# Order of the software-pipelined steps on VectorE, ScalarE and TensorE in the stage that prepares the recurrence inputs

A Trainium2 kernel in raw Bass, reviewed for correctness before it was run.

## The reference

~~~python
import numpy as np
import jax
import jax.numpy as jnp
def _softmax(x, axis=-1):
    return jax.nn.softmax(x, axis=axis)
def _gelu(x):
    return jax.nn.gelu(x, approximate=True)
def _silu(x):
    return jax.nn.silu(x)
def _sigmoid(x):
    return jax.nn.sigmoid(x)
def _layernorm(x, axis=-1, eps=1e-05):
    m = jnp.mean(x, axis=axis, keepdims=True)
    v = jnp.var(x, axis=axis, keepdims=True)
    return (x - m) / jnp.sqrt(v + eps)
def _scatter_add(tgt, idx, src, axis=0):
    return tgt.at[idx].add(src)
def _segment_sum(src, seg, n):
    return jax.ops.segment_sum(src, seg, n)
kernel_name = 'mk_lm_tower_d1_tok_ids1024_r4_8096b7'
def setup_inputs(seed: int=0):
    np.random.seed(seed)
    _w = jnp.asarray
    def _rec_inputs():
        import jax
        import jax.numpy as jnp
        _rk = jax.random.key(seed)
        x = jax.random.randint(jax.random.fold_in(_rk, 1), (32, 128), 0, 64, jnp.int32)
        return x
    x = _rec_inputs()
    def _L0_tok_setup():
        import jax, jax.numpy as jnp
        import numpy as np
        B, S, E, C, H = (8, 256, 256, 64, 16)
        LN_EPS = 1e-05
        key = jax.random.key(seed)
        ks = jax.random.split(key, 12)
        sc = 0.02
        return {'input_seq': jax.random.randint(ks[0], (B, S), 0, C, dtype=jnp.int64), 'emb_W': jax.random.normal(ks[1], (E, C), jnp.float32) * sc, 'emb_b': jax.random.normal(ks[2], (E,), jnp.float32) * sc, 'Wq': jax.random.normal(ks[3], (E, E), jnp.float32) * sc, 'bq': jax.random.normal(ks[4], (E,), jnp.float32) * sc, 'Wk': jax.random.normal(ks[5], (E, E), jnp.float32) * sc, 'bk': jax.random.normal(ks[6], (E,), jnp.float32) * sc, 'Wv': jax.random.normal(ks[7], (E, E), jnp.float32) * sc, 'bv': jax.random.normal(ks[8], (E,), jnp.float32) * sc, 'Wo': jax.random.normal(ks[9], (E, E), jnp.float32) * sc, 'bo': jax.random.normal(ks[10], (E,), jnp.float32) * sc}
    _L0_tok_all = _L0_tok_setup()
    _L0_tok_in = {k: v for k, v in _L0_tok_all.items() if k in ('emb_W', 'emb_b', 'Wq', 'bq', 'Wk', 'bk', 'Wv', 'bv', 'Wo', 'bo')}
    del _L0_tok_all
    def _L0_attn_setup():
        import jax, jax.numpy as jnp
        import numpy as np
        B, S, HID, NH = (8, 1024, 256, 16)
        D = HID // NH
        LN_EPS = 1e-05
        def _l2norm(a):
            n = jnp.sqrt(jnp.sum(a * a, axis=-1, keepdims=True))
            return a / jnp.maximum(n, 1e-12)
        key = jax.random.key(seed)
        ks = jax.random.split(key, 8)
        s = 0.02
        x = jax.random.normal(ks[0], (B, S, HID), jnp.float32)
        Wq = jax.random.normal(ks[1], (HID, NH * D), jnp.float32) * s
        Wk = jax.random.normal(ks[2], (HID, NH * D), jnp.float32) * s
        Wv = jax.random.normal(ks[3], (HID, NH * D), jnp.float32) * s
        Wbeta = jax.random.normal(ks[4], (HID, NH), jnp.float32) * s
        Wg = jax.random.normal(ks[5], (HID, NH * D), jnp.float32) * s
        Wout = jax.random.normal(ks[6], (NH * D, HID), jnp.float32) * s
        ln_g = jnp.ones((NH * D,), jnp.float32)
        ln_b = jnp.zeros((NH * D,), jnp.float32)
        return {'x': x, 'Wq': Wq, 'Wk': Wk, 'Wv': Wv, 'Wbeta': Wbeta, 'Wg': Wg, 'Wout': Wout, 'ln_g': ln_g, 'ln_b': ln_b}
    _L0_attn_all = _L0_attn_setup()
    _L0_attn_in = {k: v for k, v in _L0_attn_all.items() if k in ('Wq', 'Wk', 'Wv', 'Wbeta', 'Wg', 'Wout', 'ln_g', 'ln_b')}
    del _L0_attn_all
    def _L0_ffn_setup():
        import jax, jax.numpy as jnp
        import numpy as np
        B, S, D, E, H, K = (64, 512, 256, 32, 1024, 8)
        key = jax.random.key(seed)
        k0, k1, k2, k3 = jax.random.split(key, 4)
        x = jax.random.normal(k0, (B, S, D), jnp.float32)
        gate_w = jax.random.normal(k1, (E, D), jnp.float32) * (1.0 / np.sqrt(D))
        gate_b = jnp.zeros((E,), jnp.float32)
        w1 = jax.random.normal(k2, (E, D + 1, H), jnp.float32) * (1.0 / np.sqrt(D + 1))
        w2 = jax.random.normal(k3, (E, H + 1, D), jnp.float32) * (1.0 / np.sqrt(H + 1))
        return {'x': x, 'gate_w': gate_w, 'gate_b': gate_b, 'w1': w1, 'w2': w2}
    _L0_ffn_all = _L0_ffn_setup()
    _L0_ffn_in = {k: v for k, v in _L0_ffn_all.items() if k in ('gate_w', 'gate_b', 'w1', 'w2')}
    del _L0_ffn_all
    return {'x': x, 'L0_tok_emb_W': _L0_tok_in['emb_W'], 'L0_tok_emb_b': _L0_tok_in['emb_b'], 'L0_tok_Wq': _L0_tok_in['Wq'], 'L0_tok_bq': _L0_tok_in['bq'], 'L0_tok_Wk': _L0_tok_in['Wk'], 'L0_tok_bk': _L0_tok_in['bk'], 'L0_tok_Wv': _L0_tok_in['Wv'], 'L0_tok_bv': _L0_tok_in['bv'], 'L0_tok_Wo': _L0_tok_in['Wo'], 'L0_tok_bo': _L0_tok_in['bo'], 'L0_attn_Wq': _L0_attn_in['Wq'], 'L0_attn_Wk': _L0_attn_in['Wk'], 'L0_attn_Wv': _L0_attn_in['Wv'], 'L0_attn_Wbeta': _L0_attn_in['Wbeta'], 'L0_attn_Wg': _L0_attn_in['Wg'], 'L0_attn_Wout': _L0_attn_in['Wout'], 'L0_attn_ln_g': _L0_attn_in['ln_g'], 'L0_attn_ln_b': _L0_attn_in['ln_b'], 'L0_ffn_gate_w': _L0_ffn_in['gate_w'], 'L0_ffn_gate_b': _L0_ffn_in['gate_b'], 'L0_ffn_w1': _L0_ffn_in['w1'], 'L0_ffn_w2': _L0_ffn_in['w2']}
def reference(x, L0_tok_emb_W, L0_tok_emb_b, L0_tok_Wq, L0_tok_bq, L0_tok_Wk, L0_tok_bk, L0_tok_Wv, L0_tok_bv, L0_tok_Wo, L0_tok_bo, L0_attn_Wq, L0_attn_Wk, L0_attn_Wv, L0_attn_Wbeta, L0_attn_Wg, L0_attn_Wout, L0_attn_ln_g, L0_attn_ln_b, L0_ffn_gate_w, L0_ffn_gate_b, L0_ffn_w1, L0_ffn_w2):
    import jax
    import jax.numpy as jnp
    def _L0_tok_ref(input_seq, emb_W, emb_b, Wq, bq, Wk, bk, Wv, bv, Wo, bo):
        import jax, jax.numpy as jnp
        import numpy as np
        B, S, E, C, H = (8, 256, 256, 64, 16)
        LN_EPS = 1e-05
        emb = emb_W.T[input_seq] + emb_b
        b, s, e = emb.shape
        d = e // H
        q = (emb @ Wq.T + bq).reshape(b, s, H, d)
        k = (emb @ Wk.T + bk).reshape(b, s, H, d)
        v = (emb @ Wv.T + bv).reshape(b, s, H, d)
        scores = jnp.einsum('bqhd,bkhd->bhqk', q, k) / jnp.sqrt(jnp.float32(d))
        probs = jax.nn.softmax(scores, axis=-1)
        ctx = jnp.einsum('bhqk,bkhd->bqhd', probs, v).reshape(b, s, e)
        attn_out = ctx @ Wo.T + bo
        y = attn_out + emb
        mu = jnp.mean(y, axis=(1, 2), keepdims=True)
        var = jnp.var(y, axis=(1, 2), keepdims=True)
        return (y - mu) / jnp.sqrt(var + LN_EPS)
    def _L0_attn_ref(x, Wq, Wk, Wv, Wbeta, Wg, Wout, ln_g, ln_b):
        import jax, jax.numpy as jnp
        import numpy as np
        B, S, HID, NH = (8, 1024, 256, 16)
        D = HID // NH
        LN_EPS = 1e-05
        def _l2norm(a):
            n = jnp.sqrt(jnp.sum(a * a, axis=-1, keepdims=True))
            return a / jnp.maximum(n, 1e-12)
        b, s, _ = x.shape
        nh = Wbeta.shape[1]
        d = Wq.shape[1] // nh
        q = _l2norm((x @ Wq).reshape(b, s, nh, d))
        k = _l2norm((x @ Wk).reshape(b, s, nh, d))
        v = (x @ Wv).reshape(b, s, nh, d)
        beta = jax.nn.sigmoid(x @ Wbeta)
        qT = jnp.moveaxis(q, 1, 0)
        kT = jnp.moveaxis(k, 1, 0)
        vT = jnp.moveaxis(v, 1, 0)
        bT = jnp.moveaxis(beta, 1, 0)
        state0 = jnp.zeros((b, nh, d, d), x.dtype)
        def step(state, inp):
            qt, kt, vt, bt = inp
            kk = kt[..., :, None] * kt[..., None, :]
            bb = bt[..., None, None]
            state = state * (1.0 - bb * kk) + bb * (vt[..., :, None] * kt[..., None, :])
            out_t = jnp.einsum('bhij,bhj->bhi', state, qt)
            return (state, out_t)
        _, outs = jax.lax.scan(step, state0, (qT, kT, vT, bT))
        out = jnp.moveaxis(outs, 0, 1).reshape(b, s, nh * d)
        mu = jnp.mean(out, axis=-1, keepdims=True)
        var = jnp.mean((out - mu) ** 2, axis=-1, keepdims=True)
        out = (out - mu) / jnp.sqrt(var + LN_EPS) * ln_g + ln_b
        out = out * jax.nn.silu(x @ Wg)
        return out @ Wout
    def _L0_ffn_ref(x, gate_w, gate_b, w1, w2):
        import jax, jax.numpy as jnp
        import numpy as np
        B, S, D, E, H, K = (64, 512, 256, 32, 1024, 8)
        b, s, d = x.shape
        logits = jnp.einsum('bsd,ed->bse', x, gate_w) + gate_b
        probs = jax.nn.softmax(logits, axis=-2)
        vals_t, idx_t = jax.lax.top_k(probs.transpose(0, 2, 1), K)
        vals = vals_t.transpose(0, 2, 1)
        idx = idx_t.transpose(0, 2, 1)
        flat_idx = idx.reshape(b, K * E)
        tok = jnp.take_along_axis(x, flat_idx[:, :, None], axis=1)
        tok = tok.reshape(b, K, E, d)
        merged = jnp.einsum('bked,bke->bed', tok, vals)
        ones = jnp.ones(merged.shape[:-1] + (1,), merged.dtype)
        h = jnp.einsum('bei,eih->beh', jnp.concatenate([merged, ones], -1), w1)
        h = jax.nn.gelu(h, approximate=False)
        o = jnp.einsum('bej,ejo->beo', jnp.concatenate([h, ones], -1), w2)
        out_tok = jnp.einsum('beo,bke->bkeo', o, vals).reshape(b, K * E, d)
        out = jnp.zeros_like(x).at[jnp.arange(b)[:, None], flat_idx].add(out_tok)
        return out
    h = _L0_tok_ref(x, L0_tok_emb_W, L0_tok_emb_b, L0_tok_Wq, L0_tok_bq, L0_tok_Wk, L0_tok_bk, L0_tok_Wv, L0_tok_bv, L0_tok_Wo, L0_tok_bo)
    h = h + _L0_attn_ref(_layernorm(h, axis=-1), L0_attn_Wq, L0_attn_Wk, L0_attn_Wv, L0_attn_Wbeta, L0_attn_Wg, L0_attn_Wout, L0_attn_ln_g, L0_attn_ln_b)
    h = h + _L0_ffn_ref(_layernorm(h, axis=-1), L0_ffn_gate_w, L0_ffn_gate_b, L0_ffn_w1, L0_ffn_w2)
    return h
_drawn_inputs = setup_inputs
def setup_inputs(seed=0):
    import zlib
    import numpy as np
    out = dict(_drawn_inputs(seed))
    spreads = {'L0_attn_ln_g': (1.0, 0.6), 'L0_attn_ln_b': (0.0, 0.8), 'L0_ffn_gate_b': (0.0, 2.0)}
    factors = {'L0_tok_Wq': 200.0,
     'L0_tok_bq': 200.0,
     'L0_tok_Wk': 200.0,
     'L0_tok_bk': 200.0,
     'L0_ffn_gate_w': 8.0,
     'L0_ffn_w1': 8.0,
     'L0_ffn_w2': 8.0}
    for name, (base, spread) in spreads.items():
        noise = np.random.default_rng([zlib.crc32(name.encode()), seed]).standard_normal(out[name].shape)
        drawn = base * np.exp(spread * noise) if base else spread * noise
        out[name] = jnp.asarray(drawn.astype(out[name].dtype))
    for name, factor in factors.items():
        out[name] = (out[name] * factor).astype(out[name].dtype)
    return out
~~~

## The kernel before

This version deadlocked:

~~~text
DeadlockException: Deadlock detected!
simulate(): machine quiescent with 5 timeline(s) still parked — deadlock:
  core 0 I-1045: parked on SemWait { wait: SyncWait { sync_type: semaphore, id: 149, ant_name: Some("x_ok0"), wait_mode: sem_ge_reg, wait_value: None, wait_reg: Some("PE_tmp_1041") }, receive_overhead_ns: 12 }
  core 0 I-1109: parked on SemWait { wait: SyncWait { sync_type: semaphore, id: 97, ant_name: Some("barrier_Pool_Activation_PE_DVE_SP_release"), wait_mode: sem_ge_imm, wait_value: Some(1), wait_reg: None }, receive_overhead_ns: 0 }
  core 0 I-711: parked on SemWait { wait: SyncWait { sync_type: semaphore, id: 165, ant_name: Some("nm_ok0"), wait_mode: sem_ge_reg, wait_value: None, wait_reg: Some("Pool_tmp_707") }, receive_overhead_ns: 8 }
  core 0 I-761: parked on SemWait { wait: SyncWait { sync_type: semaphore, id: 159, ant_name: Some("sq_ok0"), wait_mode: sem_ge_reg, wait_value: None, wait_reg: Some("DVE_tmp_757") }, receive_overhead_ns: 11 }
  core 0 I-951: parked on SemWait { wait: SyncWait { sync_type: semaphore, id: 151, ant_name: Some("xt_mm0"), wait_mode: sem_ge_reg, wait_value: None, wait_reg: Some("Activation_tmp_947") }, receive_overhead_ns: 4 }
  Core 0: ACT waits for PE, PE waits for DVE, DVE waits for ACT.
  The program has branches, so an instruction said to be still to come may never run.
[cut]
~~~

Parts that the change does not touch are left out, as marked.

~~~python
import concourse.bass as bass
from concourse import mybir
from contextlib import ExitStack
F32 = mybir.dt.float32
I32 = mybir.dt.int32
ALU = mybir.AluOpType
ACT = mybir.ActivationFunctionType
AX = mybir.AxisListType
P = 128
B, T = 32, 128
E, C = 256, 64
H, D = 16, 16
X, HID, TOPK = 32, 1024, 8
KT = E // P
PAIRS = B // 2
HP = H // 2
GB = P // H
QB = P // X
QUADS = B // QB
NPROJ = 4 * E + H
HT = HID // P
EPS = 1e-5
BIG = 1e30
START = 16
# ... lines 25 to 40 left out
def tower(nc, a, out):
    with ExitStack() as life:
        sems = {}
        fresh = []
        def sem(name):
            assert name not in sems, name
            sems[name] = life.enter_context(nc.semaphore(name))
# ... lines 48 to 50 left out
        def sb(ctx, name, shape, dt=F32, side=None):
            return ctx.enter_context(nc.sbuf_tensor(name, shape, dt, **({"side": side} if side else {})))
        def pb(ctx, name, width):
            return ctx.enter_context(nc.psum_tensor(name, [P, width], F32))
# ... lines 55 to 59 left out
        m["rec_out"] = nc.dram_tensor("rec_out", [B, E, T], F32, kind="Internal").ap()
        m["exp_out"] = nc.dram_tensor("exp_out", [B, X, E], F32, kind="Internal").ap()
# ... lines 62 to 109 left out
def token_attention(nc, a, m, sem, sb):
# ... lines 111 to 134 left out
    with ExitStack() as ctx:
        ps = [ctx.enter_context(nc.psum_tensor(f"s_ps{i}", [P, 512], F32)) for i in range(8)]
# ... lines 137 to 271 left out
    with ExitStack() as ctx:
        def sbx(n, s):
            return ctx.enter_context(nc.sbuf_tensor(n, s, F32))
# ... lines 275 to 283 left out
        ps_t = [ctx.enter_context(nc.psum_tensor(f"ps_t{i}", [P, HP * P], F32)) for i in range(2)]
        ps_c = [ctx.enter_context(nc.psum_tensor(f"ps_c{i}", [P, 512], F32)) for i in range(2)]
        ps_y = [ctx.enter_context(nc.psum_tensor(f"ps_y{i}", [P, 512], F32)) for i in range(2)]
# ... lines 287 to 292 left out
        TURNS = PAIRS // 2
# ... lines 294 to 328 left out
                    softmax_input(t, 0)
                if older:
                    for s in range(2):
                        finish(t - 2, s)
                if new:
                    softmax_input(t, 1)
                if older:
                    for s in range(2):
                        output(t - 2, s, 2 * (t - 2) + s)
            step(0, older=False)
            step(1, older=False)
            with nc.vector.Fori(2, TURNS) as t:
                ch.enter(t, 2 * 4, 2)
                step(t)
            ch.leave(TURNS)
            step(TURNS, new=False)
            step(TURNS + 1, new=False)
        @block.scalar
        def _(act):
            def exponential(i, s):
                act.wait_ge(lg_ok[s], START + i + 1)
                act.wait_ge(pt_mm[s], START + i)
                nc.scalar.activation(prob[s][:], logit[s][:].rearrange("p h c -> p (h c)"),
                                     ACT.Exp).then_inc(ex_ok[s], 1)
            def copy_prob(i, s):
                act.wait_ge(pt_mm[s], START + i + 1)
                act.wait_ge(cx_mm[s], START + i)
                nc.scalar.copy(prob_t[s][:].rearrange("p g c -> p (g c)"), ps_t[s][:]).then_inc(pt_ok[s], 1)
            def copy_context(i, s):
                act.wait_ge(ct_mm[s], START + i + 1)
                act.wait_ge(y_mm[s], START + i)
                nc.scalar.copy(cx_t[s][:].rearrange("p k c -> p (k c)"), ps_y[s][:, 0:E]).then_inc(ct_ok[s], 1)
            def step(t, new=True, old=True, older=True):
                if old:
                    copy_prob(t - 1, 0)
                if new:
                    exponential(t, 0)
                if old:
                    copy_prob(t - 1, 1)
                if older:
                    for s in range(2):
                        copy_context(t - 2, s)
                if new:
                    exponential(t, 1)
            step(0, old=False, older=False)
            step(1, older=False)
            with nc.scalar.Fori(2, TURNS) as t:
                step(t)
            step(TURNS, new=False)
            step(TURNS + 1, new=False, old=False)
        @block.tensor
        def _(pe):
            def transpose_prob(i, s):
                pe.wait_ge(ex_ok[s], START + i + 1)
                pe.wait_ge(pt_ok[s], START + i)
                for g in range(HP):
                    last = nc.tensor.transpose(ps_t[s][:, g * P:(g + 1) * P], prob[s][:, g * P:(g + 1) * P], ident[:])
                last.then_inc(pt_mm[s], 1)
            def context(i, s):
                pe.wait_ge(pt_ok[s], START + i + 1)
                pe.wait_ge(cx_ok[s], START + i)
                n = 2 * D + 2
                for g in range(HP):
                    last = nc.tensor.matmul(ps_c[s][:, g * n:(g + 1) * n], prob_t[s][:, g], v_pair[:, g],
                                            start=True, stop=True)
                last.then_inc(cx_mm[s], 1)
            def transpose_context(i, s):
                pe.wait_ge(cx_ok[s], START + i + 1)
                pe.wait_ge(y_ok[s], START + i)
                for k in range(KT):
                    last = nc.tensor.transpose(ps_y[s][:, k * P:(k + 1) * P], cx[s][:, k * P:(k + 1) * P], ident[:])
                last.then_inc(ct_mm[s], 1)
            def project(i, s):
                pe.wait_ge(ct_ok[s], START + i + 1)
                for k in range(KT):
                    last = nc.tensor.matmul(ps_y[s][:, E:2 * E], cx_t[s][:, k], w_t[:, 3, k],
                                            start=k == 0, stop=k == KT - 1)
                last.then_inc(y_mm[s], 1)
            def step(t, new=True, old=True):
                for s in range(2):
                    if old:
                        context(t - 1, s)
                    if new:
                        transpose_prob(t, s)
                if old:
                    for s in range(2):
                        transpose_context(t - 1, s)
                    for s in range(2):
                        project(t - 1, s)
            step(0, old=False)
            with nc.tensor.Fori(1, TURNS) as t:
                step(t)
            step(TURNS, new=False)
UN = 8
UNITS = PAIRS * UN
TV = 2 * PAIRS
HB = E // KT // D
IB = 4
UT = 2 * IB * T
def recurrent_inputs(nc, a, m, sem, sb):
    ident, h_tab, g_tab, mhalf = m["ident"], m["h_tab"], m["g_tab"], m["mhalf"]
    cnt, stats6, same_half, tab = m["cnt"], m["stats6"], m["same_half"], m["tab"]
    w_all = sb("w_all", [P, KT, NPROJ])
    wn = sb("wn", [P, PAIRS])
    wm = sb("wm", [P, 2, PAIRS])
    dm = sb("dm", [P, PAIRS])
    ex2 = sb("ex2", [P, PAIRS])
    mean_row, var_row = sb("mean_row", [P, PAIRS]), sb("var_row", [P, PAIRS])
    mean_b = sb("mean_b", [P, PAIRS])
    varb = sb("varb", [P, 2, PAIRS])
    rstd = sb("rstd", [P, 2, PAIRS])
    shift_b = sb("shift_b", [P, PAIRS])
    with ExitStack() as ctx:
        def sbx(n, s):
            return ctx.enter_context(nc.sbuf_tensor(n, s, F32))
        x1 = [sbx(f"x1_{i}", [P, E]) for i in range(2)]
        x1_t = [sbx(f"x1_t{i}", [P, KT, P]) for i in range(2)]
        sq = [sbx(f"sq{i}", [P, 2 * H, D]) for i in range(2)]
        norm2 = [sbx(f"norm2_{i}", [P, 2 * H]) for i in range(2)]
        rnorm = [sbx(f"rnorm{i}", [P, 2 * H]) for i in range(2)]
        beta = [sbx(f"beta{i}", [P, H]) for i in range(2)]
        sig = [sbx(f"sig{i}", [P, E]) for i in range(2)]
        ps = [ctx.enter_context(nc.psum_tensor(f"st_ps{i}", [P, 512], F32)) for i in range(2)]
        ps_x = [ctx.enter_context(nc.psum_tensor(f"ps_x{i}", [P, 512], F32)) for i in range(2)]
        ps_qk = [ctx.enter_context(nc.psum_tensor(f"ps_qk{i}", [P, 2 * E], F32)) for i in range(2)]
        ps_vg = [ctx.enter_context(nc.psum_tensor(f"ps_vg{i}", [P, 2 * E], F32)) for i in range(2)]
        block = ctx.enter_context(nc.Block())
        def par(name):
            return [sem(f"{name}{i}") for i in range(2)]
        ld_a, w_ok, sum_mm, var_ok, std_ok, sh_ok = (
            sem(n) for n in ("ld_a", "w_ok", "sum_mm", "var_ok", "std_ok", "sh_ok"))
        x_ok, xt_mm, xt_ok, qk_mm, vg_mm, sq_ok, bt_ok, sg_ok, nm_ok, rn_ok, vg_free, tb_ok = (
            par(n) for n in ("x_ok", "xt_mm", "xt_ok", "qk_mm", "vg_mm", "sq_ok", "bt_ok", "sg_ok", "nm_ok", "rn_ok",
                             "vg_free", "tb_ok"))
        TURNS = PAIRS // 2
        @block.sync
        def _(sp):
            m["start"](sp)
            for n, w in enumerate(("L0_attn_Wq", "L0_attn_Wk", "L0_attn_Wv", "L0_attn_Wg")):
                sp.dma_start(w_all[:, :, n * E:(n + 1) * E], a[w].rearrange("(k p) o -> p k o", p=P)).then_inc(ld_a, 16)
            sp.dma_start(w_all[:, :, 4 * E:], a["L0_attn_Wbeta"].rearrange("(k p) o -> p k o", p=P)).then_inc(ld_a, 16)
        @block.gpsimd
        def _(pool):
            pool.wait_ge(var_ok, START + 1)
            nc.gpsimd.tensor_tensor(rstd[:], varb[:], mhalf[:].rearrange("p (n r) -> p n r", n=2), ALU.pow)\
                .then_inc(std_ok, 1)
            def roots(i, s):
                pool.wait_ge(nm_ok[s], START + i + 1)
                pool.wait_ge(tb_ok[s], START + i)
                nc.gpsimd.tensor_tensor(rnorm[s][:], norm2[s][:], mhalf[:], ALU.pow).then_inc(rn_ok[s], 1)
            with nc.gpsimd.Fori(0, TURNS) as i:
                for s in range(2):
                    roots(i, s)
        @block.vector
        def _(dve):
            ch = Chain(dve, sem("v_chain3"))
            mean_r, var_r = mean_row[:], var_row[:]
            nc.vector.tensor_scalar(wn[:], cnt[:], 1.0 / T, None, ALU.mult)
            ch.link(row_statistics(nc, ch, stats6[:], mean_r, var_r, dm[:], 0.0))
            nc.vector.tensor_tensor(wm[:, 0], wn[:], mean_r, ALU.mult).then_inc(w_ok, 1)
            dve.wait_ge(sum_mm, START + 1)
            ch.link(nc.vector.tensor_tensor(dm[:], mean_r, ps[0][:, 0:PAIRS], ALU.subtract))
            ch.link(nc.vector.tensor_tensor(ex2[:], dm[:], dm[:], ALU.mult))
            ch.link(nc.vector.tensor_tensor(ex2[:], ex2[:], var_r, ALU.add))
            nc.vector.tensor_tensor(wm[:, 1], wn[:], ex2[:], ALU.mult).then_inc(w_ok, 1)
            nc.vector.tensor_copy(mean_b[:], ps[0][:, 0:PAIRS])
            dve.wait_ge(sum_mm, START + 2)
            ch.link(nc.vector.tensor_scalar(varb[:, 0], ps[1][:, 0:PAIRS], EPS, None, ALU.add))
            nc.vector.scalar_tensor_tensor(varb[:, 1], varb[:, 0], EPS, var_r, ALU.mult, ALU.add).then_inc(var_ok, 1)
            dve.wait_ge(std_ok, START + 1)
            nc.vector.scalar_tensor_tensor(shift_b[:], mean_b[:], -1.0, rstd[:, 0], ALU.mult, ALU.mult)\
                .then_inc(sh_ok, 1)
            def rows(i, s, r):
                dve.wait_ge(xt_mm[s], START + i)
                nc.vector.tensor_scalar(x1[s][:].unsqueeze(1), h_tab[:, bass.ds(r, 1)], mean_row[:, bass.ds(r, 1)],
                                        rstd[:, 1, bass.ds(r, 1)], ALU.subtract, ALU.mult).then_inc(x_ok[s], 1)
            def norms(i, s):
                dve.wait_ge(sq_ok[s], START + i + 1)
                dve.wait_ge(rn_ok[s], START + i)
                ch.link(nc.vector.reduce_sum(norm2[s][:], sq[s][:], AX.X))
                nc.vector.tensor_scalar(norm2[s][:], norm2[s][:], 1e-24, None, ALU.max).then_inc(nm_ok[s], 1)
            def values(i, s, r):
                dve.wait_ge(bt_ok[s], START + i + 1)
                nc.vector.tensor_tensor(tab[:, bass.ds(r, 1), 3].rearrange("p o (h d) -> p (o h) d", d=D),
                                        ps_vg[s][:, 0:E].rearrange("p (h d) -> p h d", d=D),
                                        beta[s][:].unsqueeze(2).broadcast_to([P, H, D]), ALU.mult)
                dve.wait_ge(sg_ok[s], START + i + 1)
                nc.vector.tensor_tensor(g_tab[:, bass.ds(r, 1)], ps_vg[s][:, E:].unsqueeze(1), sig[s][:].unsqueeze(1),
                                        ALU.mult).then_inc(vg_free[s], 1)
            def table(i, s, r):
                dve.wait_ge(rn_ok[s], START + i + 1)
                ch.link(nc.vector.tensor_tensor(
                    tab[:, bass.ds(r, 1), 0:2].rearrange("p o j (h d) -> p (o j h) d", d=D),
                    ps_qk[s][:].rearrange("p (h d) -> p h d", d=D),
                    rnorm[s][:].unsqueeze(2).broadcast_to([P, 2 * H, D]), ALU.mult))
                nc.vector.tensor_tensor(tab[:, bass.ds(r, 1), 2].rearrange("p o (h d) -> p (o h) d", d=D),
                                        tab[:, bass.ds(r, 1), 1].rearrange("p o (h d) -> p (o h) d", d=D),
                                        beta[s][:].unsqueeze(2).broadcast_to([P, H, D]), ALU.mult).then_inc(tb_ok[s], 1)
            def step(t, new=True, old=True):
                for s in range(2):
                    if old:
                        norms(t - 1, s)
                    if new:
                        rows(t, s, 2 * t + s)
                    if old:
                        values(t - 1, s, 2 * (t - 1) + s)
                        table(t - 1, s, 2 * (t - 1) + s)
            step(0, old=False)
            with nc.vector.Fori(1, TURNS) as t:
                ch.enter(t, 2 * 2, 1)
                step(t)
            ch.leave(TURNS)
            step(TURNS, new=False)
        @block.scalar
        def _(act):
            def copy_rows(i, s):
                act.wait_ge(xt_mm[s], START + i + 1)
                act.wait_ge(qk_mm[s], START + i)
                act.wait_ge(vg_mm[s], START + i)
                nc.scalar.copy(x1_t[s][:].rearrange("p k c -> p (k c)"), ps_x[s][:, 0:E]).then_inc(xt_ok[s], 1)
            def activations(i, s):
                act.wait_ge(qk_mm[s], START + i + 1)
                act.wait_ge(tb_ok[s], START + i)
                nc.scalar.square(sq[s][:], ps_qk[s][:].rearrange("p (h d) -> p h d", d=D)).then_inc(sq_ok[s], 1)
                act.wait_ge(vg_mm[s], START + i + 1)
                nc.scalar.activation(beta[s][:], ps[s][:, 0:H], ACT.Sigmoid).then_inc(bt_ok[s], 1)
                nc.scalar.activation(sig[s][:], ps_vg[s][:, E:], ACT.Sigmoid).then_inc(sg_ok[s], 1)
            def hidden_rows(i, s, r):
                h = h_tab[:, bass.ds(r, 1)].rearrange("p o e -> p (o e)")
                nc.scalar.activation(h, h, ACT.Identity, bias=shift_b[:, bass.ds(r, 1)], scale=rstd[:, 0, bass.ds(r, 1)])
            def step(t, new=True, old=True):
                for s in range(2):
                    if new:
                        copy_rows(t, s)
                    if old:
                        activations(t - 1, s)
                        hidden_rows(t - 1, s, 2 * (t - 1) + s)
            act.wait_ge(sh_ok, START + 1)
            step(0, old=False)
            with nc.scalar.Fori(1, TURNS) as t:
                step(t)
            step(TURNS, new=False)
        @block.tensor
        def _(pe):
            for n in range(2):
                pe.wait_ge(w_ok, START + n + 1)
                nc.tensor.matmul(ps[n][:, 0:PAIRS], same_half[:], wm[:, n], start=True, stop=True).then_inc(sum_mm, 1)
            pe.wait_ge(ld_a, START + 16 * 5)
            def transpose_rows(i, s):
                pe.wait_ge(x_ok[s], START + i + 1)
                pe.wait_ge(xt_ok[s], START + i)
                for k in range(KT):
                    last = nc.tensor.transpose(ps_x[s][:, k * P:(k + 1) * P], x1[s][:, k * P:(k + 1) * P], ident[:])
                last.then_inc(xt_mm[s], 1)
            def project(i, s):
                pe.wait_ge(xt_ok[s], START + i + 1)
                pe.wait_ge(tb_ok[s], START + i)
                for k in range(KT):
                    last = nc.tensor.matmul(ps_qk[s][:], x1_t[s][:, k], w_all[:, k, 0:2 * E],
                                            start=k == 0, stop=k == KT - 1)
                last.then_inc(qk_mm[s], 1)
                pe.wait_ge(bt_ok[s], START + i)
                pe.wait_ge(vg_free[s], START + i)
                for dst, lo, n in ((ps[s][:, 0:H], 4 * E, H), (ps_vg[s][:], 2 * E, 2 * E)):
                    for k in range(KT):
                        last = nc.tensor.matmul(dst, x1_t[s][:, k], w_all[:, k, lo:lo + n],
                                                start=k == 0, stop=k == KT - 1)
                last.then_inc(vg_mm[s], 1)
            def step(t, new=True, old=True):
                for s in range(2):
                    if new:
                        transpose_rows(t, s)
                    if old:
                        project(t - 1, s)
            step(0, old=False)
            with nc.tensor.Fori(1, TURNS) as t:
                step(t)
            step(TURNS, new=False)
class Unit:
    def __init__(self, i, n):
        while n >= 2 * UN:
            i, n = i + 1, n - 2 * UN
        while n < 0:
            i, n = i - 1, n + 2 * UN
        self.i, self.n = i, n
        self.u = 2 * UN * i + n
        self.pair, self.s = 2 * i + n // UN, n // UN
        self.v = 4 * i + n // 4
        self.k, self.block = n // 4 % 2, n % 4
        self.first = n % UN == 0
def recurrence(nc, a, m, sem, sb, pb):
    ident, onehot, tab, sel, rec_out = m["ident"], m["onehot"], m["tab"], m["sel"], m["rec_out"]
    xtab = [sb(f"xtab{i}", [P, D, P]) for i in range(2)]
    utab = [sb(f"utab{i}", [P, D, P]) for i in range(2)]
    hot = [sb(f"hot{i}", [P, T]) for i in range(2)]
    q_st = [sb(f"q_st{i}", [P, E]) for i in range(2)]
    q_pos = [sb(f"q_pos{i}", [P, 2, KT, T]) for i in range(2)]
    fac = [sb(f"fac{i}", [P, UT]) for i in range(2)]
    state = [sb(f"state{i}", [P, UT]) for i in range(4)]
    read = [sb(f"read{i}", [P, 2, IB, T]) for i in range(2)]
    osb = [sb(f"osb{i}", [P, 2, T]) for i in range(2)]
    ps_x = pb("ps_xf", UT)
    ps_u = [pb(f"ps_up{i}", UT) for i in range(2)]
    ps_o = pb("ps_o", 512)
    ps_k = pb("ps_k", E)
    TURNS = PAIRS // 2
    with ExitStack() as ctx:
        block = ctx.enter_context(nc.Block())
        (k_ok, st_ok, q_mm, q_ok, x_mm, u_mm, a_ok, t_dve, t_pool, sc_ok, rd_ok, sm_ok, oe_ok) = (
            sem(n) for n in ("rk_ok", "rst_ok", "rq_mm", "rq_ok", "rx_mm", "ru_mm", "ra_ok", "rt_dve", "rt_pool",
                             "rsc_ok", "rrd_ok", "rsm_ok", "roe_ok"))
        o_st = [sem(f"rec_st{k}") for k in range(KT)]
        o_w, o_ld = sem("o_w"), sem("o_ld")
        m["o_st"], m["o_w"], m["o_ld"] = o_st, o_w, o_ld
        @block.sync
        def _(sp):
            m["start"](sp)
            dst = rec_out.rearrange("(r b) (k m i) t -> r k i m b t", b=2, k=KT, i=IB)
            def store(i, w):
                v = 4 * i + w
                sp.wait_ge(oe_ok, START + v + 1)
                for ii in range(IB):
                    sp.dma_start(dst[bass.ds(2 * i + w // 2, 1), w % 2, ii].rearrange("o m b t -> (o m) b t"),
                                 osb[w % 2][32 * ii:32 * ii + 32]).then_inc(o_st[w % 2], 16)
            load_output_constants(sp, a, m, o_w)
            for w in range(4):
                store(0, w)
            for k in range(KT):
                sp.wait_ge(o_st[k], START + 64 * 2)
            load_quad(sp, m, 0)
            with nc.sync.Fori(1, TURNS) as i:
                for w in range(4):
                    store(i, w)
        @block.gpsimd
        def _(pool):
            def readout(i, n):
                x = Unit(i, n)
                pool.wait_ge(sc_ok, START + x.u + 1)
                pool.wait_ge(sm_ok, START + x.u - 1)
                if x.first:
                    pool.wait_ge(q_ok, START + x.pair + 1)
                nc.gpsimd.tensor_tensor(read[n % 2][:], state[n % 4][:].rearrange("p (b i t) -> p b i t", b=2, i=IB),
                                        q_pos[x.s][:, :, x.k].unsqueeze(2).broadcast_to([P, 2, IB, T]), ALU.mult)\
                    .then_inc(rd_ok, 1)
            def late_updates(i, n):
                x = Unit(i, n)
                pool.wait_ge(u_mm, START + x.u - 4)
                k_feat = tab[:, bass.ds(x.pair, 1), 1, x.k * P:(x.k + 1) * P].rearrange("p o c -> p (o c)")
                out, feat = table_views(m, utab, x, 1, 1)
                nc.gpsimd.tensor_tensor(out, feat, k_feat.rearrange("p (h j) -> p h j", j=D).unsqueeze(1)
                                        .broadcast_to([P, D // 2, HB, D]), ALU.mult).then_inc(t_pool, 1)
            def turn(i, last=False):
                for n in range(2 * UN):
                    readout(i, n)
                    if n % 4 == 3 and not (last and n == 2 * UN - 1):
                        late_updates(i, n + 1)
            late_updates(0, 0)
            with nc.gpsimd.Fori(0, TURNS - 1) as i:
                turn(i)
            turn(TURNS - 1, last=True)
        @block.scalar
        def _(act):
            def statics(i, n):
                x = Unit(i, n)
                act.wait_ge(u_mm, START + x.u - UN)
                act.wait_ge(x_mm, START + x.u - UN)
                act.wait_ge(q_mm, START + x.pair - 1)
                nc.scalar.copy(hot[x.s][:].unsqueeze(1), onehot[:, bass.ds(x.pair, 1)])
                nc.scalar.copy(q_st[x.s][:].unsqueeze(1), tab[:, bass.ds(x.pair, 1), 0]).then_inc(st_ok, 1)
            def queries(i, n):
                x = Unit(i, n)
                act.wait_ge(q_mm, START + x.pair + 1)
                act.wait_ge(rd_ok, START + x.u - UN)
                nc.scalar.copy(q_pos[x.s][:], ps_x[:].rearrange("p (b w) -> p b w", b=2)[:, :, 0:KT * T]
                               .rearrange("p b (k t) -> p b k t", k=KT)).then_inc(q_ok, 1)
            def factors(i, n):
                x = Unit(i, n)
                act.wait_ge(x_mm, START + x.u + 1)
                act.wait_ge(sc_ok, START + x.u - 1)
                nc.scalar.activation(fac[n % 2][:].rearrange("p (n t) -> p n t", t=T)[:, :, 1:],
                                     ps_x[:].rearrange("p (n t) -> p n t", t=T)[:, :, 1:],
                                     ACT.Copy, bias=1.0, scale=-1.0).then_inc(a_ok, 1)
            def outputs(i, n):
                x = Unit(i, n)
                act.wait_ge(sm_ok, START + 4 * x.v + 4)
                if not (isinstance(x.v, int) and x.v < 2):
                    act.wait_ge(o_st[x.k], START + 64 * x.pair)
                nc.scalar.copy(osb[x.k][:], ps_o[:, x.k * 256:(x.k + 1) * 256].rearrange("p (b t) -> p b t", b=2))\
                    .then_inc(oe_ok, 1)
            def turn(i, first=False, last=False):
                for n in range(2 * UN):
                    if n % UN == 1 and not (last and n > UN):
                        statics(i, n - 1 + UN)
                    if not (last and n == 2 * UN - 1):
                        if n % UN == UN - 1:
                            queries(i, n + 1)
                        factors(i, n + 1)
                    if n % 4 == 1 and not (first and n == 1):
                        outputs(i, n - 5)
            statics(0, 0)
            queries(0, 0)
            factors(0, 0)
            turn(0, first=True)
            with nc.scalar.Fori(1, TURNS - 1) as i:
                turn(i)
            turn(TURNS - 1, last=True)
            outputs(TURNS - 1, 2 * UN - 4)
        @block.vector
        def _(dve):
            ch = Chain(dve, sem("v_chain4"))
            def tables(i, n, piece):
                x = Unit(i, n)
                which, half = ((0, 0), (1, 0), (0, 1))[piece]
                dve.wait_ge(k_ok, START + x.pair + 1)
                dve.wait_ge(u_mm if which else x_mm, START + x.u - 4)
                out, feat = table_views(m, utab if which else xtab, x, which, half)
                nc.vector.tensor_tensor(out, feat, ps_k[:, x.k * P:(x.k + 1) * P]
                                        .rearrange("p (h j) -> p h j", j=D).unsqueeze(1)
                                        .broadcast_to([P, D // 2, HB, D]), ALU.mult).then_inc(t_dve, 1)
            def scan(i, n):
                x = Unit(i, n)
                dve.wait_ge(a_ok, START + x.u + 1)
                dve.wait_ge(u_mm, START + x.u + 1)
                dve.wait_ge(rd_ok, START + x.u - 3)
                nc.vector.tensor_tensor_scan(state[n % 4][:], fac[n % 2][:], ps_u[n % 2][:], 0.0, ALU.mult, ALU.add)\
                    .then_inc(sc_ok, 1)
            def turn(i, last=False):
                for n in range(2 * UN):
                    scan(i, n)
                    if n % 4 < 3 and not (last and n >= 2 * UN - 4):
                        tables(i, n - n % 4 + 4, n % 4)
            for f in fac:
                ch.link(nc.vector.memset(f[:].rearrange("p (n t) -> p n t", t=T)[:, :, 0], 0.0))
            for piece in range(3):
                tables(0, 0, piece)
            with nc.vector.Fori(0, TURNS - 1) as i:
                turn(i)
            turn(TURNS - 1, last=True)
        @block.tensor
        def _(pe):
            def keys(i, n):
                x = Unit(i, n)
                pe.wait_ge(t_dve, START + 3 * x.v)
                nc.tensor.matmul(ps_k[:], ident[:],
                                 tab[:, bass.ds(x.pair, 1), 1].rearrange("p o c -> p (o c)"),
                                 start=True, stop=True).then_inc(k_ok, 1)
            def expand(dst, col, stationary, pos):
                last = None
                for b in range(2):
                    rows = slice(b * C, (b + 1) * C)
                    last = nc.tensor.matmul(dst[:, b * 512 + col * T:b * 512 + (col + 1) * T], stationary[rows],
                                            pos[rows], start=True, stop=True)
                return last
            def queries(i, n):
                x = Unit(i, n)
                pe.wait_ge(st_ok, START + x.pair + 1)
                pe.wait_ge(a_ok, START + x.u)
                for k in range(KT):
                    last = expand(ps_x, k, q_st[x.s][:, k * P:(k + 1) * P], hot[x.s])
                last.then_inc(q_mm, 1)
            def updates(i, n):
                x = Unit(i, n)
                if x.block == 0:
                    pe.wait_ge(t_dve, START + 3 * x.v + 2)
                if x.block == 2:
                    pe.wait_ge(t_pool, START + x.v + 1)
                pe.wait_ge(sc_ok, START + x.u - 1)
                for ii in range(IB):
                    last = expand(ps_u[n % 2], ii, utab[x.k][:, IB * x.block + ii], hot[x.s])
                last.then_inc(u_mm, 1)
            def factors(i, n):
                x = Unit(i, n)
                if x.block % 2 == 0:
                    pe.wait_ge(t_dve, START + 3 * x.v + (3 if x.block else 1))
# ... lines 803 to 855 left out
def recurrent_outputs(nc, a, m, sem, sb, replace_tables):
# ... lines 857 to 882 left out
    with ExitStack() as ctx:
        ps_a = ctx.enter_context(nc.psum_tensor("pq_a", [P, QB, E], F32))
        ps_g = ctx.enter_context(nc.psum_tensor("pq_g", [P, QB, E], F32))
        ps_z = ctx.enter_context(nc.psum_tensor("pq_z", [P, QB, E], F32))
        ps_h = ctx.enter_context(nc.psum_tensor("pq_h", [P, QB, E], F32))
# ... lines 888 to 1202 left out
def experts(nc, a, m, sem, sb):
# ... lines 1204 to 1210 left out
    with ExitStack() as ctx:
        ps_1 = [ctx.enter_context(nc.psum_tensor(f"ps_1{s}", [P, HID], F32)) for s in range(2)]
        ps_t = ctx.enter_context(nc.psum_tensor("ps_ht", [P, HT, P], F32))
        ps_2 = [ctx.enter_context(nc.psum_tensor(f"ps_2{s}", [P, 512], F32)) for s in range(2)]
# ... lines 1215 to 1218 left out
        TURNS = X // QB // 2
# ... lines 1220 to 1330 left out
def combine(nc, m, sem, out):
    h2, picked, exp_out = m["h2"], m["picked"], m["exp_out"]
    with ExitStack() as ctx:
        def sbx(n, s):
            return ctx.enter_context(nc.sbuf_tensor(n, s, F32))
        oq = sbx("oq", [P, QUADS, E])
        res = [sbx(f"res{s}", [P, QB, E]) for s in range(2)]
        ps_o = [ctx.enter_context(nc.psum_tensor(f"ps_fo{j}", [P, 512], F32)) for j in range(QB)]
        ps_o2 = [ctx.enter_context(nc.psum_tensor(f"ps_go{j}", [P, 512], F32)) for j in range(QB)]
# ... lines 1340 to 1345 left out
        TURNS = QUADS // 2
# ... lines 1347 to 1385 left out
_INS = ["x", "L0_tok_emb_W", "L0_tok_emb_b", "L0_tok_Wq", "L0_tok_bq", "L0_tok_Wk", "L0_tok_bk", "L0_tok_Wv",
# ... lines 1387 to 1389 left out
def kernel(**inputs):
# ... lines 1391 to 1396 left out
    for name in _INS:
        v = _np.ascontiguousarray(inputs[name])
        arrays[f"in_{name}"] = v
        args[name] = nc.dram_tensor(f"in_{name}", v.shape, _mybir.dt.from_np(v.dtype), kind="ExternalInput").ap()
    out = nc.dram_tensor("out_dram", (B, T, E), _mybir.dt.float32, kind="ExternalOutput").ap()
# ... lines 1402 to 1405 left out
~~~

## The change

The stage normalises each pair's rows, transposes them, projects them to q, k, v, gate and beta, and fills the tables that the recurrence reads. Two slots `s` alternate, and each engine's `step(t)` mixes the new trip `t` with the tail of trip `t - 1`. The change gives the three engines one compatible order. TensorE projects the old trip before it transposes the new one, ScalarE evaluates the old activations before it copies the new rows, and VectorE emits the new rows before it takes the old norms.

~~~diff
--- before.py
+++ after.py
@@ -525,13 +525,12 @@
                                         tab[:, bass.ds(r, 1), 1].rearrange("p o (h d) -> p (o h) d", d=D),
                                         beta[s][:].unsqueeze(2).broadcast_to([P, H, D]), ALU.mult).then_inc(tb_ok[s], 1)
             def step(t, new=True, old=True):
                 for s in range(2):
-                    if old:
-                        norms(t - 1, s)
                     if new:
                         rows(t, s, 2 * t + s)
                     if old:
+                        norms(t - 1, s)
                         values(t - 1, s, 2 * (t - 1) + s)
                         table(t - 1, s, 2 * (t - 1) + s)
             step(0, old=False)
             with nc.vector.Fori(1, TURNS) as t:
@@ -557,12 +556,13 @@
                 h = h_tab[:, bass.ds(r, 1)].rearrange("p o e -> p (o e)")
                 nc.scalar.activation(h, h, ACT.Identity, bias=shift_b[:, bass.ds(r, 1)], scale=rstd[:, 0, bass.ds(r, 1)])
             def step(t, new=True, old=True):
                 for s in range(2):
+                    if old:
+                        activations(t - 1, s)
                     if new:
                         copy_rows(t, s)
                     if old:
-                        activations(t - 1, s)
                         hidden_rows(t - 1, s, 2 * (t - 1) + s)
             act.wait_ge(sh_ok, START + 1)
             step(0, old=False)
             with nc.scalar.Fori(1, TURNS) as t:
@@ -595,12 +595,12 @@
                                                 start=k == 0, stop=k == KT - 1)
                 last.then_inc(vg_mm[s], 1)
             def step(t, new=True, old=True):
                 for s in range(2):
+                    if old:
+                        project(t - 1, s)
                     if new:
                         transpose_rows(t, s)
-                    if old:
-                        project(t - 1, s)
             step(0, old=False)
             with nc.tensor.Fori(1, TURNS) as t:
                 step(t)
             step(TURNS, new=False)
~~~

## The check

The check is the build for the chip, then a run in the instruction-level simulator with its race detector on. The run must end, and the outputs must be finite and agree with the reference within bounds. The ways it can end:

A. it passes
B. a data race: two accesses to the same memory (SBUF, PSUM or DRAM) that nothing orders, a PSUM bank conflict among them
C. a semaphore race: a wait that different increments can meet, or an increment or clear that is not ordered with a wait and can change what the wait sees
D. deadlock or hang: instructions wait on each other for ever, whether the build finds the cycle, the simulator stops, or the run times out
E. NaN or inf turns up in an output or on the way
F. wrong values: finite, but they differ from the reference by more than the check allows
G. a read of memory that was never written or still holds another tile's data, or an access out of bounds
H. the build refuses the kernel: no space, an operand or instruction that the hardware rules do not allow, or a check of the builder such as low-precision accumulation
I. the chip stops the program with an error

## The review, before the run

**Order of waits (the area changed).** Write P for `project`, T for `transpose_rows`, A for `activations`, C for `copy_rows`, R for `rows`, and N, V, B for `norms`, `values`, `table`. In step t the engines run:
- PE: P(t-1,0), T(t,0), P(t-1,1), T(t,1).
- ACT: A(t-1,0), C(t,0), A(t-1,1), C(t,1), each C followed by `hidden_rows`.
- DVE: R(t,0), NVB(t-1,0), R(t,1), NVB(t-1,1).

The old cycle was C(1,0) waiting for `xt_mm`, T(1,0) waiting for `x_ok`, and N(0,0) waiting for `sq_ok`. Now P(0,0) needs only `xt_ok[0]` ≥ 17, from C(0,0) in step 0. R(1,0) needs only `xt_mm[0]` ≥ 17, from T(0,0).

T(1,0), A(0,0) and C(1,0) then follow. N(0,0) gets `sq_ok[0]` = 17, Pool runs `roots(0,0)`, and B(0,0) raises `tb_ok[0]`. R(1,1) stands behind B(0,0), which needs nothing from slot 1.

For general t, every wait points to an earlier step or to an earlier item in this order. The last step with `new=False` drops R, T and C, and nothing left waits on them. Pool's order (i,0), (i,1) over 8 trips matches. No cycle found.

**Counts.** Each paired semaphore rises once per trip and slot. The chain still has two links per slot, one in `norms` and one in `table`, so `ch.enter(t, 2 * 2, 1)` still matches four per step. Step 0 has no links. `ld_a` has five DMAs, and the wait is START + 80.

**Buffers reused.**
- `x1`: R(t) waits for T(t-1) through `xt_mm`. Safe.
- `ps_x`: T(t) waits for C(t-1) through `xt_ok`. Safe.
- `x1_t`: C(t) waits on both `qk_mm` and `vg_mm` at START + t. Safe.
- `ps_qk`: P(i) waits for `tb_ok`, and `table` comes after `norms`, so the square's read is covered too. Safe.
- `ps[s]` and `ps_vg`: P(i) waits for `bt_ok` and `vg_free`; V waits for `sg_ok` before its last read. Safe against PE.
- `sq`, `beta`, `sig`: A(i) waits for `tb_ok` ≥ START + i, after all of trip i-1's VectorE readers. Safe.
- `norm2`, `rnorm`: guarded by `rn_ok` and `tb_ok`. Safe.
- `h_tab`: the in-place `hidden_rows(t-1)` follows A(t-1), which needs `qk_mm`, `xt_ok`, `xt_mm`, `x_ok` and therefore R(t-1). Safe.
- `ps[0]` from the statistics: P(0,0) is behind R(0,0), which follows `mean_b`'s copy on VectorE. Safe.

**Least trusted place.** `values` reads `ps_vg[s][:, 0:E]` after `bt_ok` alone. ScalarE may then still be reading `ps_vg[s][:, E:]` for `sig`. The tensor is 512 fp32 wide, so both are in one bank.

The second VectorE read waits for `sg_ok`; the first does not. VectorE is released as ScalarE's sigmoid over 256 columns starts, so overlap is likely. The Trainium skill's PSUM page counts two engines reading one bank and quadrant at once as a collision. No byte is written, so an ordinary race check has nothing to report; a bank check that includes reads would. The change does not touch this.

**Later stages.** The deadlocked run ended here, so it says nothing about what follows. The visible part of `recurrence` holds up: `state[n % 4]` is guarded by `rd_ok` at u-3, `fac` and `ps_u` by `sc_ok` at u-1, `osb` by `o_st`, and `utab` by `u_mm` at u-4. The PE turn and the `ps_o` waits are not shown. `ps_o` keeps two halves in one bank, so it is a second bank suspicion.

**Numerics, shapes and build.** `varb[:, 1]` = EPS·(var + EPS) + row variance is the right second layer norm after the first scale is cancelled. The floor of 1e-24 before the power of -0.5 equals the norm's 1e-12 clamp. No operand, shape or allocation changes; only calls move. The eight PSUM banks are full, as before.

Chances: A 0.60, B 0.17, C 0.03, D 0.07, E 0.01, F 0.06, G 0.03, H 0.02, I 0.01.

Forecast: A

## The result

The version failed with a data race.

~~~text
PsumBankConflict: PSUM bank conflict (core 0): DVE READ(ps_vg0) and the earlier Activation READ(ps_vg0) both use PSUM bank 6, partitions 0-31, and nothing orders them: the earlier instruction is Activation instruction #68 and engine DVE is only synchronized with Activation instructions through #67. Two engines may not access one 2048-byte PSUM bank within the same 32-partition quadrant at the same time, reads included and whether or not their bytes overlap (here partitions 0-127 on Activation and 0-127 on DVE): the bank is one single-ported RAM per partition and the hardware does not arbitrate. On trn2 the NEFF runs to completion and NRT reports TRAINIUM_NC_ERROR_TYPE_PSUM_COLLISION (NRT_EXEC_COMPLETED_WITH_ERR, code 1004), a colliding read can return corrupted data and a colliding Activation or DVE write is mostly dropped; measured for every pairing of a PE write, an Activation read or write and a DVE read or write in one block, clean across quadrants and across banks. Order the two with a semaphore wait, or put them on different banks. (neuron-cc's scheduler fences such pairs, in a pass concourse does not run; Tile serializes the accesses to each PSUM bank.)
Prior Instruction I-956 : ACT Activation out=[dt.float32@sig0_set:[[256, 128], [1, 256]]] in=[dt.float32@ps_vg0_set+256:[[512, 128], [1, 256]], 0, 1, 0] func=ActivationFunctionType.Sigmoid  update:S[sg_ok0]++1
Current Instruction I-791 : DVE TensorTensor out=[dt.float32@tab_set:R[DVE_tmp_802][[16384, 128], [1, 256]]] in=[dt.float32@ps_vg0_set:[[512, 128], [1, 256]], dt.float32@beta0_set:[[16, 128], [1, 16], [0, 16]]] op=AluOpType.mult 
~~~

## The repair

A later version passed the same check. Against the failing version:

~~~diff
--- before.py
+++ after.py
@@ -502,23 +502,22 @@
                 dve.wait_ge(xt_mm[s], START + i)
                 nc.vector.tensor_scalar(x1[s][:].unsqueeze(1), h_tab[:, bass.ds(r, 1)], mean_row[:, bass.ds(r, 1)],
                                         rstd[:, 1, bass.ds(r, 1)], ALU.subtract, ALU.mult).then_inc(x_ok[s], 1)
             def norms(i, s):
                 dve.wait_ge(sq_ok[s], START + i + 1)
                 dve.wait_ge(rn_ok[s], START + i)
                 ch.link(nc.vector.reduce_sum(norm2[s][:], sq[s][:], AX.X))
                 nc.vector.tensor_scalar(norm2[s][:], norm2[s][:], 1e-24, None, ALU.max).then_inc(nm_ok[s], 1)
             def values(i, s, r):
-                dve.wait_ge(bt_ok[s], START + i + 1)
+                dve.wait_ge(sg_ok[s], START + i + 1)
                 nc.vector.tensor_tensor(tab[:, bass.ds(r, 1), 3].rearrange("p o (h d) -> p (o h) d", d=D),
                                         ps_vg[s][:, 0:E].rearrange("p (h d) -> p h d", d=D),
                                         beta[s][:].unsqueeze(2).broadcast_to([P, H, D]), ALU.mult)
-                dve.wait_ge(sg_ok[s], START + i + 1)
                 nc.vector.tensor_tensor(g_tab[:, bass.ds(r, 1)], ps_vg[s][:, E:].unsqueeze(1), sig[s][:].unsqueeze(1),
                                         ALU.mult).then_inc(vg_free[s], 1)
             def table(i, s, r):
                 dve.wait_ge(rn_ok[s], START + i + 1)
                 ch.link(nc.vector.tensor_tensor(
                     tab[:, bass.ds(r, 1), 0:2].rearrange("p o j (h d) -> p (o j h) d", d=D),
                     ps_qk[s][:].rearrange("p (h d) -> p h d", d=D),
                     rnorm[s][:].unsqueeze(2).broadcast_to([P, 2 * H, D]), ALU.mult))
                 nc.vector.tensor_tensor(tab[:, bass.ds(r, 1), 2].rearrange("p o (h d) -> p (o h) d", d=D),
~~~

## Which parts matter

Each of these was run through the same check:

- only the part of the repair at lines 511 to 511 (from `dve.wait_ge(bt_ok[s], START + i + 1)`) of the failing version: passed the check
- only the part of the repair at lines 515 to 515 (from `dve.wait_ge(sg_ok[s], START + i + 1)`) of the failing version: failed with a data race, as before

## Why

**The fault.** ScalarE's `activations` issues two sigmoids in a row. The first reads `ps[s][:, 0:H]`, writes `beta[s]` and raises `bt_ok[s]`. The second reads `ps_vg[s][:, E:]`, writes `sig[s]` and raises `sg_ok[s]`.

VectorE's `values` begins with `dve.wait_ge(bt_ok[s], START + i + 1)` and then multiplies `ps_vg[s][:, 0:E]` by `beta[s]`. Its wait for `sg_ok` stands only after that multiply.

For the data in `beta[s]` this wait is enough. For the bank it is not. `ps_vg[s]` is `[P, 2 * E]` in fp32, so 512 × 4 = 2048 bytes, exactly one bank. The two halves belong to different engines at that moment, but to the same bank and the same 128 partitions.

**How the message arises.** Once the first sigmoid ends, VectorE may start its multiply while ScalarE is in the second one. The tool says the earlier instruction is "Activation instruction #68" and that DVE is "only synchronized with Activation instructions through #67". This fits `bt_ok` covering the first sigmoid and not the next instruction.

The prior instruction updates `sg_ok0` and reads `ps_vg0_set+256`. The current one reads `ps_vg0_set` from column 0 together with `beta0_set`. Bank 6 also fits: `ps`, `ps_x` and `ps_qk` take two banks each, and `ps_vg[0]` is the seventh tensor.

No other wait before the multiply helps. `norms` waits for `sq_ok` and `rn_ok`. `sq_ok` comes from the square, which ScalarE issues before both sigmoids, and the `rn_ok` wait there is at START + i, which the trip before meets. `rows` waits on `xt_mm`, which the transpose raises before the projection of that trip.

**Why it appears now.** The reordering did not create the fault; it uncovered it. In the version before, VectorE in loop step 1 began with `norms(t - 1, s)`, parked on `sq_ok0`, and so never reached `values`. Moving the steps ended that deadlock and let the multiply run.

**The repair.** Line 511 is the cure. With `sg_ok` as the first wait, the multiply starts only after the second sigmoid has finished, so the two engines no longer read the bank at the same time. `beta[s]` stays covered because ScalarE, whose queue is strict FIFO, issues its sigmoid before the one that raises `sg_ok`. That part alone passed the check. It orders the accesses; it does not merely quiet the checker.

Deleting the wait at line 515 is tidying, since the same wait would otherwise be made twice. Applied alone it failed with a data race, as before, because `bt_ok` is then the only wait of `values`. `bt_ok` is still used elsewhere: `project` waits on it before it overwrites `ps[s]`.

**What stays open.** The report does not say which loop trip raised it. The time lost by holding the value multiply behind the second sigmoid is not shown. Placing the value and gate halves in different banks would also separate the reads, but all eight banks are already taken in this stage; not run. The passing run of the repaired version closes the suspicions about later stages as far as this check sees.

## On a chip

Yes, if the two reads overlap in time, which the `bt_ok` release makes likely. The Trainium skill's page on PSUM reports that a ScalarE read and a VectorE read of one bank and quadrant, even at disjoint columns, raised the collision error on every measured execute and that colliding reads mostly return wrong data. No chip run of this kernel is shown.

## The review in hindsight

The review named the exact fault: `values` reads `ps_vg[s][:, 0:E]` "after `bt_ok` alone" while ScalarE may still read the other half of the same bank. It then gave B only 0.17 and forecast A.

The step that went wrong comes after "No byte is written, so an ordinary race check has nothing to report; a bank check that includes reads would." That sentence is right, but the review did not settle which kind of check it faced, and its odds leaned to the first kind without grounds. Case B expressly counts PSUM bank conflicts, and the PSUM page the review had just cited includes reads against reads.

"The change does not touch this" is true, but it carried no weight as reassurance, because untouched did not mean exercised. In the old order `norms(t - 1, s)` came first in the loop step and the deadlock report shows VectorE parked on `sq_ok0`, so `values` was never reached in that run. The review applied that reasoning to the later stages ("The deadlocked run ended here, so it says nothing about what follows") but not to the rest of this stage.

The deadlock analysis of the new order was right: the run got past the old cycle. The suspicions about `ps_o` were not borne out, since the repaired version passed.

## What to carry to other kernels

When a deadlock is repaired, treat every instruction behind the old blocking point as never tested, even if the change does not touch it. For each PSUM bank, list the accesses of ScalarE, VectorE and TensorE by bank and quadrant, not by column range, and count reads by two different engines as conflicts where nothing orders them. A semaphore that proves an operand is ready need not cover the next instruction of the same engine: check that the waits cover every earlier access to the bank by another engine.
